# A change to a kernel

A Trainium2 kernel in raw Bass. Each change is traced through the code before it is run; then its result is given, and at the end why.

## The inputs

The reference program's inputs, by name, type and shape:

~~~text
x: float32 [8, 256, 128]
ctx_768: float32 [8, 256, 96]
L0_xattn_W_Q: float32 [128, 128]
L0_xattn_W_K: float32 [96, 128]
L0_xattn_W_V: float32 [96, 128]
L0_xattn_W_O: float32 [128, 128]
L0_xattn_ln_lat_g: float32 [128]
L0_xattn_ln_lat_b: float32 [128]
L0_xattn_ln_in_g: float32 [96]
L0_xattn_ln_in_b: float32 [96]
L0_ffn_W_r: float32 [128, 128]
L0_ffn_W_k: float32 [128, 128]
L0_ffn_W_v: float32 [128, 128]
L0_ffn_mu_r: float32 [128]
L0_ffn_mu_k: float32 [128]
L1_xattn_Wq: float32 [128, 128]
L1_xattn_bq: float32 [128]
L1_xattn_Wk: float32 [96, 128]
L1_xattn_bk: float32 [128]
L1_xattn_Wv: float32 [96, 128]
L1_xattn_bv: float32 [128]
L1_xattn_W1: float32 [128, 256]
L1_xattn_b1: float32 [256]
L1_xattn_W2: float32 [256, 128]
L1_xattn_b2: float32 [128]
L1_ffn_router_w: float32 [8, 128]
L1_ffn_w_gate: float32 [8, 256, 128]
L1_ffn_w_up: float32 [8, 256, 128]
L1_ffn_w_down: float32 [8, 128, 256]
L2_xattn_Wq: float32 [128, 128]
L2_xattn_bq: float32 [128]
L2_xattn_Wk: float32 [96, 128]
L2_xattn_bk: float32 [128]
L2_xattn_Wv: float32 [96, 128]
L2_xattn_bv: float32 [128]
L2_xattn_Wo: float32 [128, 128]
L2_xattn_bo: float32 [128]
L2_ffn_ln_g: float32 [128]
L2_ffn_ln_b: float32 [128]
L2_ffn_rW: float32 [128, 8]
L2_ffn_rb: float32 [8]
L2_ffn_W1: float32 [8, 128, 256]
L2_ffn_b1: float32 [8, 256]
L2_ffn_W2: float32 [8, 256, 128]
L2_ffn_b2: float32 [8, 128]
L3_xattn_ln1_g: float32 [128]
L3_xattn_ln1_b: float32 [128]
L3_xattn_ln2_g: float32 [96]
L3_xattn_ln2_b: float32 [96]
L3_xattn_Wq: float32 [128, 128]
L3_xattn_bq: float32 [128]
L3_xattn_Wk: float32 [96, 128]
L3_xattn_bk: float32 [128]
L3_xattn_Wv: float32 [96, 128]
L3_xattn_bv: float32 [128]
L3_xattn_Wo: float32 [128, 128]
L3_xattn_bo: float32 [128]
L3_ffn_gate_w: float32 [8, 128]
L3_ffn_w1: float32 [8, 128, 128]
L3_ffn_w2: float32 [8, 128, 128]
L3_ffn_w3: float32 [8, 128, 128]
L3_ffn_w1s: float32 [1, 128, 128]
L3_ffn_w2s: float32 [1, 128, 128]
L3_ffn_w3s: float32 [1, 128, 128]
~~~

## The kernel

This version passes the check below. Parts that the changes do not touch are left out, as marked.

~~~python
from contextlib import ExitStack
import math
import concourse.bass as bass
from concourse import mybir
import numpy as np
F32 = mybir.dt.float32
BF16 = mybir.dt.bfloat16
I32 = mybir.dt.int32
ALU = mybir.AluOpType
ACT = mybir.ActivationFunctionType
AX = mybir.AxisListType.X
P = 128
B = 8
T = 256
D = 128
C = 96
NT = B * T // P
EPS = 1e-5
NBLK = 4
BLK = B * T // NBLK
BT = BLK // P
E = 8
HEADS = {"att0": 8, "att1": 16, "att2": 8}
SLOTS = {
    "att0": [(0, 0), (0, 1), (1, 0), (1, 1), (0, 2), (2, 0)],
    "att1": [(0, 0), (0, 1), (1, 0), (1, 1), (0, 2), (2, 0), (1, 2), (2, 1), (2, 2)],
    "att2": [(0, 0), (0, 1), (1, 0), (1, 1), (0, 2), (2, 0)],
}
TWO_ONES = float(np.array([0x3F803F80], np.uint32).view(np.float32)[0])
MAXROW = 96
PACKS = {
    "consts": [("ident", 128), ("index", 8), ("upper", 128), ("iota", 128), ("earlier", 64), ("fulls", 8)],
    "att0": [("wq", 128), ("wk", 128), ("wv", 128), ("xg", 1), ("xb", 1), ("cg", 1), ("cb", 1), ("wo", 128)],
    "ffn0": [("wr", 128), ("wk", 128), ("wv", 128), ("mur", 1), ("muk", 1)],
    "att1": [("wq", 128), ("wk", 128), ("wv", 128), ("bq", 1), ("bk", 1), ("bv", 256),
             ("w1", 256), ("b1", 2), ("w2", 256), ("bo", 128)],
    "moe1": [("router", 8), ("experts", 6144)],
    "att2": [("wq", 128), ("wk", 128), ("wv", 128), ("bq", 1), ("bk", 1), ("bv", 128), ("wo", 128), ("bo", 128)],
    "moe2": [("router", 8), ("rb", 8), ("xg", 1), ("xb", 1), ("w1", 2048), ("b1", 16), ("w2", 2048), ("b2", 128)],
    "att3": [("wq", 128), ("wk", 128), ("wv", 128), ("bq", 1), ("bk", 1), ("bv", 128), ("wo", 128), ("bo", 128),
             ("xg", 1), ("xb", 1), ("cg", 1), ("cb", 1)],
    "moe3": [("router", 8), ("w1", 9 * 128), ("w3", 9 * 128), ("w2", 9 * 128)],
}
STAGES = [s for s in PACKS if s != "consts"]
ATT = ("att0", "att1", "att2")
FLOWS = {"att0": ("att0", "att1"), "att2": ("att2",)}
EARLY = ("att2", 0)
EARLY_BEATS = [(), (), (), (0, 1), (2, 3), (4, 5), (6,), (7,)]
MOE = ("moe1", "moe2", "moe3")
SORTED = ("moe1",)
EXPERT = {"moe1": 768}
PARTS = 2
FIRST_PART = 5
PART = (range(0, 2 * FIRST_PART), range(2 * FIRST_PART, NT))
NORMED = (range(0, 8), range(8, 10), range(10, NT))
CHUNKS = ((0, 1, 2, 3), (4, 5, 6, 7), (8, 9), (10, 11, 12, 13), (14, 15))
FIRST_CHUNK = 3
def part_tiles(g):
    return E + (2 * P * len(PART[g]) - E) // P
PART_AT = (0, part_tiles(0))
TILES = (part_tiles(0), part_tiles(1))
ALL_TILES = sum(TILES)
AHEAD = 6
ALONE = (PART_AT[1] - 1, PART_AT[1])
KEPT = 4
BACK = 16
SORT_STEPS = {"stats": ((-1, 6), (0, 3)), "rstd": ((-1, 7), (0, 4)), "norm": ((-1, 9), (0, 7)), "logits": (0, 12),
              "top": (1, 1), "exp": (1, 1), "first": (1, 2), "second": (1, 3), "mark": (1, 3), "rank": (1, 7),
              "place": (1, 4), "weigh": (1, 5), "load": (2, 6)}
TURN_STEPS = ((-1, 11), (-1, 13), (0, 10))
SEND_STEPS = ((1, 4, range(0, 5)), (2, 4, range(5, 10)))
ZERO_STEPS = range(-14, -2)
ZEROINGS = len(ZERO_STEPS) + 1
SORT_BEATS = {"norm": (-1, 0), "turn": (0, 1), "logits": 2, "top": 3, "exp": 3, "first": (4, 5), "second": (6, 7),
              "mark": 7, "rank": 7, "place": (8, 9, 11), "weigh": 10}
# ... lines 76 to 81 stand in the diff
GROUP = 4
STRIP = P // GROUP
REGIONS = 2
COL_BEAT = {8: 3, 16: 6}
GROUP_LAG = 5
VALUE_BEAT = 4
NORM_BEAT = {8: 4, 16: 7}
PLACE_BEAT = {8: 5, 16: 7}
MIX_BEATS = {"stats": (5, 5), "rstd": (6, 6), "norm": (7, 10), "turn": (3, 5), "turned": (4, 6), "rk": (6, 10), "gate": (7, 11),
             "gated": (5, 6), "mixed": (6, 7)}
CHAIN = ("turn", "finish", "turn_o", "ot", "proj", "hid", "proj2", "residual")
CHAIN_BEATS = {8: (1, 2, 4, 5, 6, None, None, 7), 16: (1, 2, 4, 5, 6, 7, 9, 10)}
H = HEADS
PER_BATCH = {s: (1, 8) for s in ATT}
PER_MIX = {"ffn0": (1, 8)}
ALL_ATT = {s: (1, 8) for s in (*ATT, "att3")}
AT_ONCE = ("moe1", "moe2", "att3", "moe3")
GROUPS = {s: PART if s in SORTED else (range(0, NT - BT), range(NT - BT, NT)) for s in ("moe1", "moe2", "att3", "moe3")}
ROUTE_STEPS = {"moe1": 41, "moe2": 21, "moe3": 17}
NORM_GROUPS = {s: (len(NORMED), 1) if s in SORTED else (2, 1) for s in AT_ONCE}
CHUNKED = {s: (len(CHUNKS), 1) for s in SORTED}
EVENTS = {
    "stats_taken": {**PER_BATCH, **NORM_GROUPS},
    "moments_ready": {**PER_BATCH, **NORM_GROUPS},
    "var_ready": {**PER_BATCH, **NORM_GROUPS},
    "rstd_ready": {**PER_BATCH, **NORM_GROUPS},
    "z_ready": {**PER_BATCH, **{s: (4, 1) for s in AT_ONCE}, **CHUNKED},
    "zt_psum": {**PER_BATCH, **{s: (4, 1) for s in AT_ONCE}, **CHUNKED, "att3": (8, 1)},
    "zt_ready": {**PER_BATCH, **{s: (4, 1) for s in AT_ONCE}, **CHUNKED, "att3": (8, 1)},
    "x_plus": {"moe2": (2, 1)},
    "x_updated": {**ALL_ATT, "moe2": (8, 4), "moe3": (1, 4)},
    "joined": {s: (NT, 1) for s in SORTED},
    "qk_psum": ALL_ATT,
    "v_psum": ALL_ATT,
    "qk_ready": ALL_ATT,
    "v_ready": ALL_ATT,
    "o_ready": ALL_ATT,
    "ot_psum": ALL_ATT,
    "ot_ready": ALL_ATT,
    "proj_psum": ALL_ATT,
    "xb_ready": {s: (1, 8) for s in ("att1", "att2", "att3")},
    "qk0_ready": PER_BATCH, "qkrest_ready": PER_BATCH, "qk1_ready": PER_BATCH, "qk2_ready": PER_BATCH,
    "rows_psum": {s: (H[s], 8) for s in ATT},
    "max_done": {s: (H[s], 8) for s in ATT},
    "max_split": {s: (3, 8) for s in ATT},
    "max_ready": PER_BATCH,
    "maxt_psum": PER_BATCH,
    "maxt_ready": PER_BATCH,
    "cols_psum": {s: (H[s], 8) for s in ATT},
    "exp_ready": {s: (H[s], 8) for s in ATT},
    "av_done": {s: (H[s] // GROUP, 8) for s in ATT},
    "nd_ready": {s: (REGIONS, 8) for s in ATT},
    "nd_psum": PER_BATCH,
    "den_read": PER_BATCH,
    "hid_psum": {"att1": (1, 8)},
    "hid_ready": {"att1": (1, 8)},
    "mix_stats_taken": PER_MIX,
    "mix_moments_ready": PER_MIX,
    "mix_var_ready": PER_MIX,
    "mix_rstd_ready": PER_MIX,
    "mix_z_ready": PER_MIX,
    "mix_zt_psum": PER_MIX,
    "mix_zt_ready": PER_MIX,
    "mix_scaled": {"ffn0": (2, 1)},
# ... lines 146 to 158 left out
    "pt_ready": {"att3": (1, 8)},
    "pv_psum": {"att3": (1, 8)},
    "logits_psum": {s: (2, 1) for s in MOE},
    "route_steps": {s: (2 * n, 1) for s, n in ROUTE_STEPS.items()},
    "route_exp_in": {s: (2, 1) for s in MOE},
    "route_exp": {s: (2, 1) for s in MOE},
    "weights_ready": {s: (2, 1) for s in MOE},
    "wt_psum": {s: (4, 1) for s in ("moe2", "moe3")},
    "wt_ready": {s: (4, 1) for s in ("moe2", "moe3")},
    "bias_psum": {"moe2": (4, 1)},
    "bias_added": {"moe2": (4, 1)},
    "up_psum": {"moe1": (ALL_TILES, 1), "moe2": (16, 4), "moe3": (9, 4)},
    "gate_done": {"moe1": (ALL_TILES, 1), "moe3": (9, 4)},
    "h_ready": {"moe1": (ALL_TILES, 1), "moe2": (16, 4), "moe3": (9, 4)},
    "y_psum": {"moe1": (ALL_TILES, 1), "moe2": (8, 4), "moe3": (9, 4)},
    "picked": {s: (PARTS, 1) for s in SORTED},
    "ranks_psum": {s: (PARTS, 1) for s in SORTED},
    "placed_ready": {s: (PARTS, 1) for s in SORTED},
    "experts_ready": {s: (PARTS, 1) for s in SORTED},
    "taken_psum": {s: (ALL_TILES, 1) for s in SORTED},
    "taken_ready": {s: (ALL_TILES, 1) for s in SORTED},
    "ht_psum": {s: (ALL_TILES, 1) for s in SORTED},
    "ht_ready": {s: (ALL_TILES, 1) for s in SORTED},
    "y_ready": {s: (ALL_TILES, 1) for s in SORTED},
    "zs_ready": {"moe3": (8, 4)},
}
class Counts:
    def __init__(self):
        self.base = {}
        for name, stages in EVENTS.items():
            total = 0
            for s in STAGES:
                self.base[name, s] = total
                per, steps = stages.get(s, (0, 0))
                total += per * steps
    def done(self, name, stage, b, k=None):
        if stage == "att1" and isinstance(b, int) and b < 0:
            stage, b = "att0", b + B
        per, steps = EVENTS[name][stage]
        base = self.base[name, stage]
        k = per - 1 if k is None else k
        if isinstance(b, int):
            if b < 0 or (b == 0 and k < 0 and stage != "att1"):
                return base
            if b >= steps:
                return base + per * steps
        return b * per + (base + k + 1)
def build(nc, args, out):
    counts = Counts()
    done = counts.done
    with ExitStack() as ctx:
        def sb(name, shape, dt=F32):
            return ctx.enter_context(nc.sbuf_tensor(name, shape, dt))
        sem = {name: ctx.enter_context(nc.semaphore(name)) for name in EVENTS}
        loaded = {name: ctx.enter_context(nc.semaphore(f"loaded_{name}"))
                  for name in (*PACKS, "x0", "ctx0", "x", "ctx", "ctxt")}
        stack_in = [ctx.enter_context(nc.semaphore(f"stack_in{i}")) for i in range(3)]
        maxrow_in = [ctx.enter_context(nc.semaphore(f"maxrow_in{i}")) for i in range(3)]
        const_ready = ctx.enter_context(nc.semaphore("const_ready"))
        maxrow_ones = ctx.enter_context(nc.semaphore("maxrow_ones"))
        rows_padded = ctx.enter_context(nc.semaphore("rows_padded"))
        values_padded = ctx.enter_context(nc.semaphore("values_padded"))
        wt_out = ctx.enter_context(nc.semaphore("wt_out"))
        scale_in = [ctx.enter_context(nc.semaphore(f"scale_in{i}")) for i in range(2)]
# ... lines 223 to 229 stand in the diff
        x_sb = sb("x_sb", [P, NT, D])
        ctx_sb = sb("ctx_sb", [P, NT, C])
        ctxt_sb = sb("ctxt_sb", [C, B * T])
        cols = {s: sum(n for _, n in PACKS[s]) for s in PACKS}
        pack = {s: sb(f"pack_{s}", [P, cols[s]]) for s in PACKS if s not in MOE}
        moe_pack = sb("pack_moe", [P, max(cols[s] for s in MOE)])
        for s in MOE:
            pack[s] = moe_pack
        def par(stage, name, rows=P):
            at = 0
            for n, w in PACKS[stage]:
                if n == name:
                    return pack[stage][0:rows, at:at + w]
                at += w
            raise KeyError(name)
        ident = par("consts", "ident")
        ident16 = sb("ident16", [P, P], BF16)
        upper16 = sb("upper16", [P, P], BF16)
        ones16 = sb("ones16", [P, P], BF16)
        index8 = par("consts", "index")
        stats = sb("stats", [P, NT, 6])
        moments = sb("moments", [P, NT, 2])
        var_eps = sb("var_eps", [P, 2, NT])
        rstd = sb("rstd", [P, 2, NT])
        neghalf = sb("neghalf", [P, 2, NT])
        z = sb("z", [P, NT, D])
        zt = sb("zt", [P, B, 1 + T])
        ct = sb("ct", [C, 2, T])
        qk = sb("qk", [P, 2, T])
        qk_rest = sb("qk_rest", [P, 2, T])
        qk_parts = sb("qk_parts", [P, 6, T], BF16)
        values = {n: sb(f"values{n}", [P, 3, 2, n, STRIP]) for n in (8, 16)}
        stack = [sb(f"stack{i}", [P, 16, 2, T], BF16) for i in range(3)]
        negmax_of = [sb(f"negmax{i}", [P, 2, 16]) for i in range(2)]
        negmax = negmax_of[0]
        negmax_rest = sb("negmax_rest", [P, 2, 16])
        negmax_parts = sb("negmax_parts", [P, 2, 48], BF16)
        maxt = sb("maxt", [48, T], BF16)
        exps = sb("exps", [P, RING, 2 * T])
        nd = sb("nd", [P, REGIONS, T])
        rden = sb("rden", [P, 2, 16])
        o = sb("o", [P, 2, D])
        ot = sb("ot", [P, T])
        hid = sb("hid", [P, 2, T])
        xb = sb("xb", [P, 2, D])
        lg = sb("lg", [P, NT, E])
        rt = [sb(f"rt{i}", [P, NT, E]) for i in range(3)]
        rs = [sb(f"rs{i}", [P, NT]) for i in range(4)]
        weights = sb("weights", [P, NT, E])
        late8 = sb("late8", [P, BACK, P])
        wt = late8[0:E, :, :].rearrange("p n d -> p (n d)")
        back = late8
        gated = sb("gated", [P, 2, BLK])
        ht = sb("ht", [P, 2, 2, BLK])
        late = stack[0][:, :, :, :].rearrange("p h a t -> p (h a t)").bitcast(F32).rearrange("p (n t) -> p n t", t=BLK)
        scale_sb, zs = late[:, 0:2, :], late[:, 2:4, :]
        def flat(tile, at, *shape, bits=32):
            words = tile.rearrange("p h a t -> p (h a t)")[:, 2 * at:]
            n = math.prod(shape)
            words = words[:, 0:2 * n].bitcast(F32) if bits == 32 else words[:, 0:n]
            if len(shape) == 2:
                return words.rearrange("p (a b) -> p a b", a=shape[0])
            return words.rearrange("p (a b c) -> p a b c", a=shape[0], b=shape[1]) if len(shape) == 3 else words
        def lists_of(s):
# ... lines 294 to 297 left out
        placed = sb("placed", [P, 2, NT], I32)
        share = sb("share", [P, 2, NT])
# ... lines 300 to 321 left out
        gathered = [nc.dram_tensor(f"gathered_{g}", (TILES[g] * P, D), F32, kind="Internal").ap() for g in range(PARTS)]
        averaged = {(s, g): nc.dram_tensor(f"outputs_{s}_{g}", (TILES[g] * P, D), F32, kind="Internal").ap()
                    for s in SORTED for g in range(PARTS)}
        ps = ctx.enter_context(nc.psum_tensor("ps", [P, 8, 512], F32))
# ... lines 326 to 333 left out
        def max_chain(link):
            return lambda s: [row_beats(s)[-1] + MAX_CHAIN[H[s]]["split turn copy".split().index(link)]]
        def head_number(s, a, u):
            return B * sum(H[t] for t in ATT[:ATT.index(s)]) + a * H[s] + u
# ... lines 338 to 343 left out
        def buf(s, b):
            return (B * ATT.index(s) + b) % 3
# ... lines 346 to 360 left out
        def due(flow, step, u, role, beats):
            tail, total = step[0], B * len(FLOWS[flow])
            lag, at = "pmad".index(role), 0
# ... lines 364 to 376 left out
        def chain(link):
            def beats(s):
                k = CHAIN_BEATS[H[s]][CHAIN.index(link)]
                return [] if k is None or (s != "att1" and link in ("hid", "proj2")) else [region_beats(s)[-1] + k - H[s]]
            return beats
        def region_beats(s):
            per = H[s] // GROUP // REGIONS
            return [k + 1 for k in group_beats(s)[per - 1::per]]
        def mix_step(flow, g):
            return [b if flow == "att0" and valid(b) else None for b in (g - 4, g - 5, g - 6)]
        def logits_at(s, tiles):
            if s in SORTED:
                first = GROUPS[s][0 if tiles[0] in GROUPS[s][0] else 1][0]
                return ps[:, SIDE, (tiles[0] - first) * E:(tiles[-1] + 1 - first) * E]
            bank = SIDE if tiles[0] in GROUPS[s][1] else 1 if s == "moe3" else 5
            return ps[:, bank, tiles[0] * E:(tiles[-1] + 1) * E]
        def turn_bank(s, i):
            if s in SORTED:
                return (TURN, TURN, TURN, 5, 6)[i]
            return (0, 1, 0, 6)[i] if s in MOE else (6, SIDE, 6, 6)[i]
        def chunks_of(s):
            return CHUNKS if s in SORTED else tuple(range(4 * i, 4 * i + 4) for i in range(4))
        def last_chunk(s, g):
            return [i for i, chunk in enumerate(chunks_of(s)) if chunk[-1] <= GROUPS[s][g][-1]][-1]
        def qk_bank(s, p):
            return 6 if s == EARLY[0] and p <= 1 else TURN
        def turn_event(s, i):
            return 4 if s == "att3" and i == 3 else i
        def context_event(i):
            return 4 + i if i else 3
        def wt_bank(s, i):
            return (2, 3, SIDE, SIDE)[i] if s == "moe3" else SIDE
        def mix_at(what, heads):
            return MIX_BEATS[what][heads == 16]
        def batch_before(s, b, back):
            n = B * ATT.index(s) + b - back
            return (ATT[n // B], n % B) if n >= 0 else None
        def valid(b):
            return 0 <= b < B
        def wait(eng, name, stage, b, k=None):
            value = done(name, stage, b, k)
            if isinstance(value, int) and value <= 0:
                return
            eng.wait_ge(sem[name], value)
        def before(stage):
            names = [s for s in STAGES if s != "ffn0"]
            return names[names.index(stage) - 1] if names.index(stage) else None
        def after(stage):
            return STAGES[STAGES.index(stage) + 1]
        def wait_x(eng, stage):
            prev = before(stage)
            if prev:
                eng.wait_ge(sem["x_updated"], done("x_updated", prev, 99))
        def uses(s, b):
            return [st for st in ATT for i in range(B)
                    if buf(st, i) == buf(s, b) and (ATT.index(st), i) <= (ATT.index(s), b)]
        def stack_total(s, b):
            return sum(16 * len(SLOTS[st]) for st in uses(s, b))
        def ranks_at(s, g):
            n = len(GROUPS[s][g])
            return ps[:, (0, 5)[g], 0:(n + 1) * E].rearrange("p (n e) -> p n e", e=E)
        def part_of(j):
            return int(j >= PART_AT[1])
        def serial(s, j):
            return SORTED.index(s) * ALL_TILES + j
        def ring(s, j, n):
            return serial(s, j) % n, 16 * (serial(s, j) // n + 1)
        def arrival(s, j):
# ... lines 445 to 450 stand in the diff
        def wait_outputs(eng, s, g):
            for j in range(PART_AT[g] + TILES[g] - KEPT, PART_AT[g] + TILES[g]):
                i, landed = ring(s, j, KEPT)
                eng.wait_ge(y_out[i], landed)
        def sort_at(what, tail, u):
            return SORT_STEPS[what] == (tail, u)
        def maxrow_total(s, b):
            return 16 * len(uses(s, b))
        block = ctx.enter_context(nc.Block())
        @block.sync
        def _(sp):
            xin = args["x"].rearrange("(n p) d -> p n d", p=P)
            cin = args["ctx"].rearrange("(n p) d -> p n d", p=P)
            sp.dma_start(x_sb[:, 0:2, :], xin[:, 0:2, :]).then_inc(loaded["x0"], 16)
            sp.dma_start(ctx_sb[:, 0:2, :], cin[:, 0:2, :]).then_inc(loaded["ctx0"], 16)
            for s in ("consts", "att0"):
                sp.dma_start(pack[s][:, :], args[s]).then_inc(loaded[s], 16)
            sp.dma_start(x_sb[:, 2:, :], xin[:, 2:, :]).then_inc(loaded["x"], 16)
            sp.dma_start(ctx_sb[:, 2:, :], cin[:, 2:, :]).then_inc(loaded["ctx"], 16)
            for s in ("ffn0", "att1"):
                sp.dma_start(pack[s][:, :], args[s]).then_inc(loaded[s], 16)
            sp.dma_start(ctxt_sb[:, :], args["ctxt"]).then_inc(loaded["ctxt"], 16)
            for s in ("moe1", "att2", "att3"):
                sp.dma_start(pack[s][:, 0:cols[s]], args[s]).then_inc(loaded[s], 16)
# ... lines 475 to 481 stand in the diff
                if j + n > AHEAD:
                    wait(sp, "taken_psum", s, 0, j + n - 1 - AHEAD)
                at = (j - PART_AT[g]) * P
                sp.dma_start(taken[:, i:i + n, :], gathered[g][at:at + n * P, :].rearrange("(n p) d -> p n d", p=P))\
                    .then_inc(taken_in[i], 16)
            def clear_rows(n):
                count = ALL_TILES // len(ZERO_STEPS) + 1
                for g in range(PARTS):
                    lo, hi = max(n * count, PART_AT[g]), min((n + 1) * count, PART_AT[g] + TILES[g])
                    if lo < hi:
                        sp.wait_ge(zeros_made, 1)
                        at = slice((lo - PART_AT[g]) * P, (hi - PART_AT[g]) * P)
                        sp.dma_start(gathered[g][at, :].rearrange("(n p) d -> p n d", p=P),
                                     y_kept[:, 0:1, :].to_broadcast([P, hi - lo, P])).then_inc(zeros_out, 16)
            def store_output(s, j):
                i, landed = ring(s, j, KEPT)
                wait(sp, "y_ready", s, 0, j)
                at = (j - PART_AT[part_of(j)]) * P
                sp.dma_start(averaged[s, part_of(j)][at:at + P, :], y_kept[:, i, :])\
                    .then_inc(y_out[i], 16)
            for flow in FLOWS:
                if flow == "att2":
                    for j in range(ALL_TILES + AHEAD):
                        if j < ALL_TILES:
                            load_tile("moe1", j)
                        if j >= AHEAD:
                            store_output("moe1", j - AHEAD)
                for g, heads, (s, p), (sm, m), (sa, a), (sd, d), (sn, n) in steps_of(flow):
                    if valid(p):
                        nh, dh, i = H[s], D // H[s], buf(s, p)
                        if s == "att1" and p < 3:
                            sp.wait_ge(rows_padded, p + 1)
                        if (s, p) == EARLY:
                            wait(sp, "experts_ready", "moe1", 0)
                        wait(sp, "cols_psum", s, p - 3)
                        for j, (qa, kc) in enumerate(SLOTS[s]):
                            if j == 0:
                                wait(sp, "qk0_ready", s, p)
                            if j == 1:
                                wait(sp, "qk1_ready", s, p)
                            if j == 4:
                                wait(sp, "qk2_ready", s, p)
                            n = len(SLOTS[s])
                            sp.dma_start(stack[i][j:j + n * (dh - 1) + 1:n, 0:nh, :, :],
                                         qk_parts[:, qa:3 + kc + 1:3 + kc - qa, :]).then_inc(stack_in[i], 16)
                    if flow == "att0" and g in ZERO_STEPS:
                        clear_rows(g - ZERO_STEPS[0])
                    if (s, p) == EARLY:
                        wait(sp, "y_psum", "moe1", 0)
                        sp.dma_start(pack["moe2"][:, 0:cols["moe2"]], args["moe2"]).then_inc(loaded["moe2"], 16)
                    if valid(m):
                        wait(sp, "maxt_ready", sm, m)
                        wait(sp, "cols_psum", sm, m - 3)
                        i = buf(sm, m)
                        sp.dma_start(stack[i][MAXROW:MAXROW + 3, 0:H[sm], 0, :], maxt[0:3 * H[sm], :])\
                            .then_inc(maxrow_in[i], 16)
            sp.wait_ge(sem["x_updated"], done("x_updated", "moe2", 99))
            sp.dma_start(pack["moe3"][:, 0:cols["moe3"]], args["moe3"]).then_inc(loaded["moe3"], 16)
            def spread(first, last):
                at = slice(first * BLK, (last + 1) * BLK)
                wait(sp, "wt_ready", "moe3", 0, last)
                sp.dma_start(scratch[:, at], wt[:, at]).then_inc(wt_out, 16)
            spread(0, NBLK - 2)
            sp.wait_ge(wt_out, 16)
            def store(blk):
                wait(sp, "x_updated", "moe3", blk)
                sp.dma_start(out.rearrange("(n p) d -> p n d", p=P)[:, blk * BT:(blk + 1) * BT, :],
                             x_sb[:, blk * BT:(blk + 1) * BT, :]).then_inc(stored, 16)
            for blk in range(NBLK):
                if blk == 1:
                    spread(NBLK - 1, NBLK - 1)
                if blk == NBLK - 1:
                    sp.wait_ge(wt_out, 32)
                for e in range(E):
                    n = blk * E + e
                    if n >= 2:
                        wait(sp, "zs_ready", "moe3", (n - 2) // E, (n - 2) % E)
                    src = scratch[e:e + 1, blk * BLK:(blk + 1) * BLK].broadcast_to([P, BLK])
                    sp.dma_start(scale_sb[:, n % 2, :], src).then_inc(scale_in[n % 2], 16)
# ... lines 561 to 563 left out
            sp.wait_ge(stored, 16 * NBLK)
        @block.vector
        def _(dve):
# ... lines 567 to 574 left out
            def take_stats(s, n, context):
                if n < 2 and s == "att0":
                    dve.wait_ge(loaded["x" if n else "x0"], 16)
                    dve.wait_ge(loaded["ctx" if n else "ctx0"], 16)
# ... lines 579 to 606 left out
            def stats_all(s, g, tiles):
                if tiles[-1] == NT - 1:
# ... lines 609 to 632 left out
            def plus_norm(s, g):
                tiles = GROUPS[s][g]
# ... lines 635 to 680 left out
            def beat(flow, step, u):
# ... lines 682 to 698 left out
                if valid(p) and u == 1:
                    wait(dve, "qk_ready", s, p)
                    if total + tail > 0 or flow == "att2":
                        prev_s, prev_b = (s, p - 1) if p else (ATT[ATT.index(s) - 1], B - 1)
# ... lines 703 to 718 left out
                if nxt in SORTED:
# ... lines 720 to 738 left out
                elif tail == 1 and u == 6:
                    stats_all(nxt, 0, GROUPS[nxt][0])
                elif tail == 2 and u == 1:
                    apply_all(nxt, 0, GROUPS[nxt][0])
# ... lines 743 to 791 left out
            def single_head():
                s = "att3"
                dve.wait_ge(loaded[s], 16)
                stats_all(s, 1, GROUPS[s][1])
                apply_all(s, 1, GROUPS[s][1])
                for step in range(B + 2):
# ... lines 798 to 803 left out
                    if step >= 3 and 2 * (step - 3) in GROUPS["moe3"][0]:
# ... lines 805 to 809 left out
                    if step == B:
                        moments_all("moe3", 0, GROUPS["moe3"][0])
# ... lines 812 to 833 left out
                    if step == B:
                        apply_all("moe3", 0, GROUPS["moe3"][0])
# ... lines 836 to 838 left out
            def router_of(s, g):
                ts = slice(GROUPS[s][g][0], GROUPS[s][g][-1] + 1)
                n = len(GROUPS[s][g])
# ... lines 842 to 850 left out
            def route_logits(s, g):
                chain, over, idx, lgg, rtg, rsg, wg = router_of(s, g)
                lp = logits_at(s, GROUPS[s][g]).rearrange("p (n e) -> p n e", e=E)
                wait(dve, "logits_psum", s, 0, g)
                if s == "moe2":
                    rb = par(s, "rb").unsqueeze(1).to_broadcast([P, len(GROUPS[s][g]), E])
# ... lines 857 to 879 left out
            def route_weights(s, g):
# ... lines 881 to 892 left out
                assert s in SORTED or steps_taken[s] == (g + 1) * ROUTE_STEPS[s]
                assert s in SORTED or all(steps_taken[t] == 2 * ROUTE_STEPS[t] for t in SORTED), steps_taken
                wait(dve, "weights_ready", s, 0, g)
            def mark_picks(s, g):
# ... lines 897 to 899 left out
                n = len(GROUPS[s][g])
# ... lines 901 to 903 left out
            def place_tokens(s, g, part):
                chain, over, idx, e_all, rtg, rsg, wg = router_of(s, g)
                tiles, at = GROUPS[s][g], lists_of(s)
# ... lines 907 to 939 left out
            def join_outputs(s, t):
                for k in range(2):
                    n, landed = fetched(s, t, k)
                    dve.wait_ge(back_in[n], landed)
# ... lines 944 to 948 left out
            def beside_tile(s, j):
                at = SORT_BEATS
                if j in at["norm"]:
                    apply_all(s, len(NORMED) - 1, CHUNKS[FIRST_CHUNK + at["norm"].index(j)])
                if j == at["top"]:
                    route_logits(s, 1)
                if j in at["first"]:
                    route_pick(s, 1, (0,), at["first"].index(j))
                if j in at["second"]:
                    route_pick(s, 1, (1,), at["second"].index(j))
# ... lines 959 to 962 left out
                if j in at["place"]:
                    place_tokens(s, 1, at["place"].index(j))
                if j in JOIN_TILES:
                    join_outputs(s, JOIN_TILES.index(j))
                if j in EARLY_TILES:
                    beside_last_tiles(EARLY_TILES.index(j))
# ... lines 969 to 977 left out
            def sorted_tiles(s):
                for j in range(-2, ALL_TILES + 1):
# ... lines 980 to 985 left out
                    if 0 <= j - 1:
                        i, landed = ring(s, j - 1, KEPT)
                        dve.wait_ge(sem["y_psum"], done("y_psum", s, 0, j - 1))
                        if landed > 16:
                            dve.wait_ge(y_out[i], landed - 16)
# ... lines 991 to 1025 left out
            def block_of(s, blk, first=False, final=False):
                for e in range(E):
# ... lines 1028 to 1037 left out
                    if final and s == "moe2" and e == 1:
                        stats_all("att3", 0, GROUPS["att3"][0])
                    if final and s == "moe2" and e == 3:
                        apply_all("att3", 0, GROUPS["att3"][0])
            def experts(s):
                dve.wait_ge(loaded[s], 16)
                if s in SORTED:
# ... lines 1045 to 1050 left out
                stats_all(s, 1, GROUPS[s][1])
                apply_all(s, 1, GROUPS[s][1])
# ... lines 1053 to 1091 left out
        def _(pool):
# ... lines 1093 to 1151 left out
                            last = pool.memset(to[:, :, i, :, at:at + 1], 1.0)
                last.then_inc(values_padded, 1)
            def attention(flow):
                first = FLOWS[flow][0]
                nxt = after(FLOWS[flow][-1])
                make_rstd(first, 0, first == "att0") if (first, 0) != EARLY else None
                pad_values() if first == "att0" else None
                total = B * len(FLOWS[flow])
                for tail, heads, (s, p), (sm, m), (sa, a), (sd, d), (sn, n) in steps_of(flow):
                    f, f1, f2 = mix_step(flow, tail + total)
                    if valid(d) and d == 0:
                        pool.wait_ge(loaded[sd], 16)
                    for u in range(heads):
                        if u == 0 and valid(n):
                            make_rstd(sn, n, sn == "att0")
                        if u == mix_at("rstd", heads) and f is not None:
                            wait(pool, "mix_moments_ready", "ffn0", f)
                            wait(pool, "mix_z_ready", "ffn0", f - 1)
                            pool.tensor_scalar(mix_var[:, :], mix_moments[:, :, 1], 1.0, EPS, ALU.mult, ALU.add)\
                                .then_inc(sem["mix_var_ready"], 1)
                            wait(pool, "mix_var_ready", "ffn0", f)
                            pool.tensor_tensor(mix_rstd[:, :], mix_var[:, :], neghalf[:, 0, 0:2], ALU.pow)\
                                .then_inc(sem["mix_rstd_ready"], 1)
                        if u == 1 and valid(p):
                            wait(pool, "qk0_ready", s, p)
                            pool.tensor_tensor(qk_rest[:, :, :], qk[:, :, :], qk_parts[:, 0:6:3, :], ALU.subtract)\
                                .then_inc(sem["qkrest_ready"], 1)
                        if u == 2 and valid(p):
                            wait(pool, "qkrest_ready", s, p)
                            pool.tensor_copy(qk_parts[:, 1:6:3, :], qk_rest[:, :, :]).then_inc(sem["qk1_ready"], 1)
                            wait(pool, "qk1_ready", s, p)
                            pool.tensor_tensor(qk_parts[:, 2:6:3, :], qk_rest[:, :, :], qk_parts[:, 1:6:3, :],
                                               ALU.subtract).then_inc(sem["qk2_ready"], 1)
                        if u == 3 and valid(d) and sd != "att0":
                            add_bias(sd, d)
                        for i in range(len(NORMED) - 1) if nxt in SORTED else ():
                            if (tail, u) == SORT_STEPS["rstd"][i]:
                                make_rstd_all(nxt, i, NORMED[i])
                        for at_tail, at_beat, tiles in SEND_STEPS if nxt in SORTED else ():
                            if (tail, u) == (at_tail, at_beat):
                                send_rows(nxt, 0, tiles)
                        b = total + tail + 3
                        if flow == EARLY[0] and u in (3, 7) and valid(b) and b >= FETCHED_EARLY:
                            for k in range(2):
                                fetch_output("moe1", 2 * b + u // 4, k)
                        if u == 5 and valid(p) and s == "att1" and p < 3:
                            wait(pool, "cols_psum", s, p - 3)
                            pool.memset(stack[buf(s, p)][0:MAXROW, 0:8, 1, :].bitcast(F32), 0.0).then_inc(rows_padded, 1)
                        for st, b, _ in due(flow, (tail, heads), u, "m", max_chain("split")):
                            split_max(st, b)
                        if u == mix_at("mixed", heads) and f2 is not None:
                            wait(pool, "gated", "ffn0", f2)
                            xs = x_sb[:, 2 * f2:2 * f2 + 2, :]
                            pool.tensor_tensor(xs, xs, gv.rearrange("p (t c) -> p t c", t=2), ALU.add)\
                                .then_inc(sem["mixed"], 1)
                    if tail == 1 and nxt not in SORTED:
                        make_rstd_all(nxt, 0, GROUPS[nxt][0])
                    if f1 is not None:
                        wait(pool, "gate_ready", "ffn0", f1)
                        wait(pool, "val_psum", "ffn0", f1 - 1)
                        pool.tensor_tensor(kact, krelu, krelu, ALU.mult).then_inc(sem["kact_ready"], 1)
            def send_rows(s, g, tiles):
                if tiles[0] == GROUPS[s][g][0]:
                    pool.wait_ge(zeros_out, 16 * ZEROINGS) if s == SORTED[0] and g == 0 else None
# ... lines 1216 to 1223 stand in the diff
                    wait_outputs(pool, s, g)
                n, landed = fetched(s, t, k)
# ... lines 1226 to 1231 stand in the diff
                make_rstd_all(s, len(NORMED) - 1, NORMED[-1])
                send_rows(s, 1, GROUPS[s][1])
                for t in range(2 * FETCHED_EARLY):
                    for k in range(2):
                        fetch_output(s, t, k)
                    if t == 5:
                        make_rstd(EARLY[0], 0, False)
            for s in STAGES:
                if s in FLOWS:
                    attention(s)
                if s in ("ffn0", *ATT):
                    continue
                pool.wait_ge(loaded[s], 16)
                if s in SORTED:
                    sorted_tiles(s)
                    continue
                if s == "att3":
                    make_rstd_all(s, 0, GROUPS[s][0])
                make_rstd_all(s, 1, GROUPS[s][1])
                if s == "att3":
                    for d in range(B):
                        if d == B - 2:
                            make_rstd_all("moe3", 0, GROUPS["moe3"][0])
                        add_bias(s, d)
        @block.scalar
        def _(act):
            act.wait_ge(const_ready, 1)
            def copy_turned(s, p):
                wait(act, "zt_psum", s, p)
                wait(act, "qk_psum", s, p - 1)
                dst = zt[:, 0, 1:1 + T]
                if s == "att0":
                    wait(act, "v_psum", s, p - 1)
                    nc.scalar.activation(dst, ps[:, TURN, 0:T], ACT.Identity, bias=par(s, "xb"), scale=par(s, "xg"))
                    last = nc.scalar.activation(ct[:, 0, :], ps[0:C, TURN, T:2 * T], ACT.Identity, bias=par(s, "cb", C),
                                                scale=par(s, "cg", C))
                else:
                    last = nc.scalar.activation(dst, ps[:, qk_bank(s, p), 0:T], ACT.Copy)
                last.then_inc(sem["zt_ready"], 1)
            def copy_all(s, chunks=range(4)):
                if chunks[0] == 0:
                    act.wait_ge(loaded[s], 16)
                for i in chunks:
                    wait(act, "zt_psum", s, 0, turn_event(s, i))
                    wait(act, "qk_psum", before(s), 99) if s in MOE else None
                    chunk = chunks_of(s)[i]
                    dst = zt[:, chunk[0] // 2:chunk[-1] // 2 + 1, 1:1 + T]
                    src = ps[:, turn_bank(s, i), 0:len(chunk) * P].rearrange("p (b t) -> p b t", t=T)
                    if s in ("moe2", "att3"):
                        last = nc.scalar.activation(dst, src, ACT.Identity, bias=par(s, "xb"), scale=par(s, "xg"))
                    else:
                        last = nc.scalar.activation(dst, src, ACT.Copy)
                    last.then_inc(sem["zt_ready"], 1)
            def fill_stacks(i):
                rows = stack[i][64:MAXROW, 8:16, :, :].rearrange("p h a t -> p (h a t)").bitcast(F32)
                nc.scalar.activation(rows, zt[64:MAXROW, 0, 0:1].to_broadcast([MAXROW - 64, 8 * T]), ACT.Copy)
                fill_ones(i)
            def fill_ones(i):
                ones = stack[i][MAXROW:MAXROW + 3, :, 1, :].bitcast(F32)
                half = neghalf[MAXROW:MAXROW + 3, 0, 0:1].unsqueeze(2).to_broadcast([3, 16, T // 2])
                nc.scalar.activation(ones, half, ACT.Copy, scale=-2.0 * TWO_ONES).then_inc(maxrow_ones, 1)
            def beat(flow, step, u):
                tail, heads, (s, p), (sm, m), (sa, a), (sd, d), (sn, n) = step
                total, nxt = B * len(FLOWS[flow]), after(FLOWS[flow][-1])
                f, f1, f2 = mix_step(flow, tail + total)
                if nxt in SORTED:
                    if (tail, u) in TURN_STEPS:
                        copy_all(nxt, [TURN_STEPS.index((tail, u))])
# ... lines 1300 to 1377 left out
            def copy_max(s, m):
                wait(act, "maxt_psum", s, m)
                if (s, m) != ("att0", 0):
                    prev_s, prev_b = (s, m - 1) if m else (ATT[ATT.index(s) - 1], B - 1)
# ... lines 1382 to 1385 left out
            def route_exp(s, g):
                ts = slice(GROUPS[s][g][0], GROUPS[s][g][-1] + 1)
# ... lines 1388 to 1458 left out
            def sorted_tiles(s):
                for j in range(-2, ALL_TILES):
# ... lines 1461 to 1473 left out
                    if j in SORT_BEATS["turn"]:
                        copy_all(s, [FIRST_CHUNK + SORT_BEATS["turn"].index(j)])
                    if j == SORT_BEATS["exp"]:
                        route_exp(s, 1)
                    if j in EARLY_TILES:
                        beside_last_tiles(EARLY_TILES.index(j))
# ... lines 1480 to 1506 left out
            for s in STAGES:
# ... lines 1508 to 1514 left out
                elif s in SORTED:
# ... lines 1516 to 1519 left out
        def _(pe):
# ... lines 1521 to 1529 left out
            def turn_all(s, chunks=range(4)):
                for i in chunks:
                    wait(pe, "z_ready", s, 0, i)
                    if i == 2 and s not in SORTED:
                        wait(pe, "zt_ready", s, 0, 0)
                    if s in SORTED and 0 < i < FIRST_CHUNK:
# ... lines 1536 to 1539 left out
            def logits(s, g):
                pe.wait_ge(loaded[s], 16)
                wait(pe, "zt_ready", s, 0, last_chunk(s, g))
                for t in GROUPS[s][g]:
# ... lines 1544 to 1633 left out
            def turn_averages(s, d):
                wait(pe, "nd_ready", s, d)
                wait(pe, "x_updated", s, d - 1) if d or before(s) not in SORTED else None
# ... lines 1637 to 1641 left out
            def beat(flow, step, u):
# ... lines 1643 to 1724 left out
                if nxt in SORTED:
                    if (tail, u) in TURN_STEPS:
                        wait(pe, "qk_ready", FLOWS[flow][-1], 99)
                        wait(pe, "hid_ready", FLOWS[flow][-1], B - 5 + (tail == 0))
                        turn_all(nxt, [TURN_STEPS.index((tail, u))])
# ... lines 1730 to 1845 left out
            def rank_tokens(s, g):
                n = len(GROUPS[s][g])
# ... lines 1848 to 1862 left out
            def sorted_tiles(s):
                for j in range(-2, ALL_TILES + 2):
                    if 0 <= j + 2 < ALL_TILES:
                        i = ring(s, j + 2, AHEAD)[0]
                        head, landed = arrival(s, j + 2)
                        pe.wait_ge(taken_in[head], landed)
# ... lines 1869 to 1892 left out
                    if j in SORT_BEATS["turn"]:
                        turn_all(s, [FIRST_CHUNK + SORT_BEATS["turn"].index(j)])
# ... lines 1895 to 1898 left out
                    if j in EARLY_TILES:
                        beside_last_tiles(EARLY_TILES.index(j))
# ... lines 1901 to 1956 left out
            for s in STAGES:
# ... lines 1958 to 1960 left out
                if before(s) in SORTED:
# ... lines 1962 to 1968 left out
                elif s in SORTED:
# ... lines 1970 to 1972 left out
def columns(inputs):
# ... lines 1974 to 1995 left out
    got["consts"] = {"ident": np.eye(P, dtype=np.float32), "index": row(np.arange(E, dtype=np.float32) - E),
# ... lines 1997 to 2029 left out
        at = 0
# ... lines 2031 to 2036 left out
def kernel(**inputs):
# ... lines 2038 to 2040 left out
    ctx = np.asarray(inputs["ctx_768"]).reshape(B * T, C)
    arrays = {"x": x.reshape(B * T, D), "ctx": ctx, "ctxt": ctx.T, **columns(inputs)}
# ... lines 2043 to 2050 left out
~~~

## The check

Each version is built for the chip and then run in the instruction-level simulator with its race detector on. The run must end, and the outputs must be finite and agree with the reference within bounds. A version can fail by a data race, a semaphore race, a deadlock, NaN or inf, wrong values, a read of memory that it has not written, or a refusal by the build. The simulator fills memory that was never written with NaN and refuses most reads of bytes that still belong to an earlier tile. The race detector takes semaphore waits and drains, with what follows from them, as order. Queue order serves between TensorE's matmuls and transposes, except in the row-tile case below; on another engine it does not order a compute instruction's write after an earlier compute instruction's read, whatever the distance. It also counts as data races, when nothing orders them, two engines on one PSUM bank and 32-partition quadrant, reads included; two matmuls from different row tiles of one tiling mode into one bank and quadrant; and two Pool instructions in which different Q7 cores both read or both write the same 16 partitions, the cores being counted from each operand's start partition. A wait on an engine's compute instruction covers its earlier compute instructions. Most reads of SBUF or PSUM bytes last written under another tensor's name are refused, padding included.

## Change 1, to the kernel above

~~~diff
--- before.py
+++ after.py
@@ -76,6 +76,7 @@
 EARLY_TILES = (34, 35, 37, 38, 40, 41, 43, 45)
 JOIN_TILES = (32, 33, 35, 36, 38, 39, 41, 42)
 FETCHED_EARLY = 4
+IN_FLIGHT = 2
 ROW_BEATS = {8: [1, 2, 3, 4, 4, 5, 5, 6], 16: [1 + u for u in range(16)]}
 MAX_CHAIN = {8: (0, 2, 2), 16: (0, 3, 3)}
 RING = 8
@@ -223,7 +224,7 @@
         stored = ctx.enter_context(nc.semaphore("stored"))
         zeros_made = ctx.enter_context(nc.semaphore("zeros_made"))
         zeros_out = ctx.enter_context(nc.semaphore("zeros_out"))
-        sent = [ctx.enter_context(nc.semaphore(f"sent{i}")) for i in range(PARTS)]
+        sent = [ctx.enter_context(nc.semaphore(f"sent{i}")) for i in range(IN_FLIGHT)]
         taken_in = [ctx.enter_context(nc.semaphore(f"taken_in{i}")) for i in range(AHEAD)]
         y_out = [ctx.enter_context(nc.semaphore(f"y_out{i}")) for i in range(KEPT)]
         back_in = [ctx.enter_context(nc.semaphore(f"back_in{i}")) for i in range(BACK)]
@@ -445,6 +446,9 @@
             head = j if j in ALONE or j % 2 == 0 else j - 1
             same = [k for k in range(head + 1) if (k in ALONE or k % 2 == 0) and k % AHEAD == head % AHEAD]
             return head % AHEAD, 16 * len(same)
+        def sending(s, t, k):
+            n = (SORTED.index(s) * NT + t) * 2 + k
+            return n % IN_FLIGHT, 16 * (n // IN_FLIGHT + 1)
         def fetched(s, t, k):
             n = (SORTED.index(s) * NT + t) * 2 + k
             return n % BACK, 16 * (n // BACK + 1)
@@ -475,7 +479,8 @@
             def load_tile(s, j):
                 g, (i, landed) = part_of(j), ring(s, j, AHEAD)
                 if j == PART_AT[g]:
-                    sp.wait_ge(sent[g], 16 * 2 * len(GROUPS[s][g]) * (SORTED.index(s) + 1))
+                    for k in range(IN_FLIGHT):
+                        sp.wait_ge(sent[k], sending(s, GROUPS[s][g][-1] + 1, k)[1] - 16)
                 n = 1 if j in ALONE else 2
                 if j not in ALONE and j % 2:
                     return
@@ -1216,8 +1221,11 @@
                     wait(pool, "placed_ready", s, 0, g)
                 for t in tiles:
                     for k in range(2):
+                        i, landed = sending(s, t, k)
+                        if landed > 16:
+                            pool.wait_ge(sent[i], landed - 16)
                         at = bass.IndirectOffsetOnAxis(ap=placed[:, k, t:t + 1], axis=0)
-                        pool.indirect_dma_start(gathered[g], at, z[:, t, :], None).then_inc(sent[g], 16)
+                        pool.indirect_dma_start(gathered[g], at, z[:, t, :], None).then_inc(sent[i], 16)
             def fetch_output(s, t, k):
                 g = int(t in GROUPS[s][1])
                 if t == GROUPS[s][g][0] and k == 0:
@@ -1226,6 +1234,10 @@
                 if landed > 16:
                     at = 2 * (t - BACK // 2) + k
                     wait(pool, "joined", s, 0, at // 2)
+                at = 2 * t + k - IN_FLIGHT
+                if at >= 0:
+                    m, arrived = fetched(s, at // 2, at % 2)
+                    pool.wait_ge(back_in[m], arrived)
                 at = bass.IndirectOffsetOnAxis(ap=placed[:, k, t:t + 1], axis=0)
                 pool.indirect_dma_start(back[:, n, :], None, averaged[s, g], at).then_inc(back_in[n], 16)
             def sorted_tiles(s):
~~~

### Trace

1. The hunks in diff order.
- A constant `IN_FLIGHT = 2` is added.
- The list `sent` has `IN_FLIGHT` semaphores instead of `PARTS`, so still two, named `sent0` and `sent1`.
- A host helper `sending(s, t, k)` maps a send to a semaphore index and a count.
- `load_tile` on the SP queue replaces one wait on `sent[g]` with waits on `sent[0]` and `sent[1]`.
- `send_rows` on Pool gets a wait on `sent[i]` before a scatter, and the scatter increments `sent[i]` instead of `sent[g]`. Buffers touched are `z`, `placed` and DRAM `gathered[g]`.
- `fetch_output` on Pool gets a wait on `back_in[m]` for the gather two places earlier. Buffers touched are `back`, `placed` and DRAM `averaged`.

2. Constants.
- `PART` is tiles 0..9 and 10..15.
- `part_tiles(0)` is 8 + 2552//128 = 27 and `part_tiles(1)` is 8 + 1528//128 = 19.
- So `PART_AT` is (0, 27) and `ALL_TILES` is 46.
- `SORTED` holds only `moe1`, so `SORTED.index(s)` is 0 and `NT` is 16.

3. The numbering in `sending`. Here n = 2t + k, so n % 2 = k and the count is 16·(t + 1).
- Sends of t=0 get (0, 16) and (1, 16).
- t=1 gets 32 on each, t=9 gets 160, t=10 gets 176 and t=15 gets 256.

Every value of n from 0 to 31 is sent once. Part 0 goes by `SEND_STEPS` with `range(0, 5)` then `range(5, 10)`, and part 1 goes by `send_rows(s, 1, GROUPS[s][1])`. Within one Pool stream the attention beats come before `sorted_tiles`, so n rises in issue order. Each scatter adds 16, so the counts agree with the increments.

4. Can the Pool wait `landed - 16` pass early?
- For t=0 `landed` is 16 and no wait is made.
- For t=1, k=0 the wait is `sent[0]` >= 16, met only by the whole of send n=0.
- For t=10, k=0 it is 160, met by ten whole sends.

The Trainium skill's page on DMA warns that two DMAs in flight on one semaphore can fill each other's count. Here the wait leaves one unfinished DMA per semaphore, so every multiple of 16 has one meaning. In the old code many were in flight, but only the total was waited for.

5. Does SP still wait for all the writes of `gathered[g]`?
- At j=0 the call is `sending(s, 10, k)[1] - 16`: n is 20 or 21, the count is 176, and the wait is 160 on each semaphore. That covers exactly ten sends with k=0 and ten with k=1, the same twenty that 320 on `sent[0]` covered.
- At j=27 the call uses t=16: n is 32 or 33, the count is 272, and the wait is 256. All sixteen sends of each k are covered, part 1's six included.

The tile index 16 only enters arithmetic; no array is indexed with it. The read `gathered[g][at:at + n * P, :]` follows these waits on the same queue.

6. Could the sharing of `sent` across both parts make a semaphore race? Part 1's first send would raise `sent[0]` past 160 while SP may not yet have executed its wait for 160. That increment cannot come before 160 is reached: Pool waits for `sent[0]` >= 160 before issuing t=10, k=0. For k=1, `pool.wait_ge(sent[1], 160)` does the same. The set of increments that satisfies SP's wait is therefore fixed, and a count that climbs later leaves a `wait_ge` true. Nothing printed clears the semaphore. No ambiguity remains.

7. Does the order against the zero rows survive? `pool.wait_ge(zeros_out, 16 * ZEROINGS)` runs in the first call with g=0, before any scatter, and Pool executes part 1 after it. The new waits sit after that line. `placed_ready` is still waited for ahead of the loop over `tiles`. Both remain in force.

8. Can Pool deadlock in `send_rows`? Each new wait is for a DMA that Pool has already issued, and that DMA had its own conditions met before issue. It needs no later instruction of Pool. Other engines may stall on Pool's events for longer, but no cycle is formed, since a DMA transfer waits for no engine.

9. The numbering in `fetch_output`.
- `sorted_tiles` fetches t in `range(8)`, so n = 0..15.
- `attention` with flow `att2` has total 8 and uses `b = total + tail + 3` with b from 4 to 7. At u=3 it fetches t=2b and at u=7 t=2b+1, each with k=0 and 1. That gives n = 16..31 in rising order.

The new line computes `at = 2 * t + k - IN_FLIGHT`.
- For n=0 and 1 it is negative and skipped.
- For n=2, at=0 and `fetched(s, 0, 0)` gives (0, 16).
- For n=16 (t=8, k=0), at=14 and `fetched(s, 7, 0)` gives (14, 16).
- For n=18, at=16 and `fetched(s, 8, 0)` gives (0, 32).
- For n=31, at=29 gives (13, 32).

Each target was issued two calls before.

10. Are those waits unambiguous? `back_in[0]` reaches 16 by n=0 and goes on only with n=16, which Pool issues after its wait at n=2 and after `joined`. The value 32 needs n=16 to land whole. DVE's own wait in `join_outputs` uses the same counts. Pool adds a reader and no increment.

11. Does a new wait close a cycle through `joined`? At n=16 Pool first waits for `joined` of t=0, as before, then for `back_in[14]` >= 16. Gather n=14 was issued in `sorted_tiles`, so it finishes without DVE. At n=20 (t=10, k=0) `wait_outputs` for part 1 is unchanged and comes first; gather 18 is already issued. The `make_rstd(EARLY[0], 0, False)` at t=5 now follows two waits for landed gathers per t, which only delays it. A cycle is not found.

12. Python names. In `fetch_output`, `at` is rebound to the `IndirectOffsetOnAxis` just before use, and `n` still holds the slot from `fetched(s, t, k)`; the new line writes `m, arrived`. In `send_rows`, `i, landed` are set per send and `at` follows. `sending` is defined in `build` before the engine blocks, beside `fetched`. A wait on a semaphore has no operand in SBUF or PSUM to be illegal. A few lines of the kernel are left out; whether any names `sent` cannot be seen, and no printed line outside the diff does.

13. Space and memory hazards. No tensor, slot or PSUM bank is added, and the semaphore count is unchanged. No wait is removed except the one replaced in step 5. The scatters of one part write separate rows as before, now with at most two outstanding, so no new overlap arises.

14. Weighing. Both added throttles wait for DMAs that Pool has already issued, and the counts agree at the first, middle and last trips. The riskiest access is SP's first read of each `gathered[g]`, closed by the two waits at 160 and at 256. The shared count across parts is closed by Pool's wait at 160 before t=10. The forecast is that the version passes; the remaining doubt is a use of `sent` in an unprinted line.

Verdict before the run: it passes the check (chance of passing: 94 in 100).

### Result

The version passed the check.

## Why change 1 passed

A near version failed with a semaphore race:

~~~text
SemaphoreRace: Pool (I-4224) waits for semaphore $213 sent0 >= 16, which can be met by Pool (I-4218) (incremented it to 16) and also by Pool (I-4221) (incremented it to 32): on hardware the wait may pass after either.
~~~

From that version to this one:

~~~diff
--- before.py
+++ after.py
@@ -225,5 +225,5 @@
         zeros_made = ctx.enter_context(nc.semaphore("zeros_made"))
         zeros_out = ctx.enter_context(nc.semaphore("zeros_out"))
-        sent = [ctx.enter_context(nc.semaphore(f"sent{i}")) for i in range(PARTS)]
+        sent = [ctx.enter_context(nc.semaphore(f"sent{i}")) for i in range(IN_FLIGHT)]
         taken_in = [ctx.enter_context(nc.semaphore(f"taken_in{i}")) for i in range(AHEAD)]
         y_out = [ctx.enter_context(nc.semaphore(f"y_out{i}")) for i in range(KEPT)]
@@ -447,4 +447,7 @@
             same = [k for k in range(head + 1) if (k in ALONE or k % 2 == 0) and k % AHEAD == head % AHEAD]
             return head % AHEAD, 16 * len(same)
+        def sending(s, t, k):
+            n = (SORTED.index(s) * NT + t) * 2 + k
+            return n % IN_FLIGHT, 16 * (n // IN_FLIGHT + 1)
         def fetched(s, t, k):
             n = (SORTED.index(s) * NT + t) * 2 + k
@@ -477,5 +480,6 @@
                 g, (i, landed) = part_of(j), ring(s, j, AHEAD)
                 if j == PART_AT[g]:
-                    sp.wait_ge(sent[g], 16 * 2 * len(GROUPS[s][g]) * (SORTED.index(s) + 1))
+                    for k in range(IN_FLIGHT):
+                        sp.wait_ge(sent[k], sending(s, GROUPS[s][g][-1] + 1, k)[1] - 16)
                 n = 1 if j in ALONE else 2
                 if j not in ALONE and j % 2:
@@ -1218,9 +1222,9 @@
                 for t in tiles:
                     for k in range(2):
-                        n = 2 * (t - GROUPS[s][g][0]) + k
-                        if n >= IN_FLIGHT:
-                            pool.wait_ge(sent[g], 16 * (n - IN_FLIGHT + 1))
+                        i, landed = sending(s, t, k)
+                        if landed > 16:
+                            pool.wait_ge(sent[i], landed - 16)
                         at = bass.IndirectOffsetOnAxis(ap=placed[:, k, t:t + 1], axis=0)
-                        pool.indirect_dma_start(gathered[g], at, z[:, t, :], None).then_inc(sent[g], 16)
+                        pool.indirect_dma_start(gathered[g], at, z[:, t, :], None).then_inc(sent[i], 16)
             def fetch_output(s, t, k):
                 g = int(t in GROUPS[s][1])
~~~

The likeliest place to break was the throttle in `send_rows`, where two scatters may be outstanding. The near version counted both on `sent[g]`: at n=2 it waited for 16 while sends 0 and 1 were each still able to bring that count up. The message names this: `sent0 >= 16` "can be met by Pool (I-4218)" and "also by Pool (I-4221)". The Trainium skill's DMA page gives the ground: a DMA's engines finish independently, so two DMAs in flight on one semaphore can fill each other's count.

In this version `return n % IN_FLIGHT, 16 * (n // IN_FLIGHT + 1)` splits the sends over two semaphores, and `pool.wait_ge(sent[i], landed - 16)` lets only one unfinished scatter count on each. Every multiple of 16 then has one incrementer.

The semaphores now run across both parts. SP's wait for 160 on each, before j=0, stays fixed because Pool itself waits for 160 before it sends t=10; before j=27 SP waits for 256 on each. The rule comes from the message, and the skill page supports it. A chip run of either version: not run.

The trace in hindsight. The forecast was right. Step 4 decided it: "one unfinished DMA per semaphore", and step 6 closed the sharing across parts by the 160 waits. The counts 27, 19, 46, 160, 176, 256 and 320 recompute. Step 11 is loose: `make_rstd` at t=5 "follows two waits for landed gathers per t"; at t=0 both values of `at` are negative, so there are none, giving ten waits over t=0 to 5. Nothing rests on it. Step 13's "write separate rows as before" depends on how `placed` is filled, in left-out lines. The pass settles for the simulator the doubt about a use of `sent` in an unprinted line and the cycle sought in step 11.

To carry over. When a change caps the DMAs in flight, check that no two unfinished DMAs count on the semaphore that the throttle waits for at an intermediate value; one semaphore per in-flight slot keeps each multiple of 16 unambiguous.
